# A change to a kernel

A Trainium2 kernel in Tile for eight cores. Each change is traced through the code before it is run; then its result is given, and at the end why.

## The inputs

From the reference program:

~~~python
kernel_name = 'mk_seq_postln_d1_jaxref_r8_dfd1be'
_drawn_inputs = setup_float32
def setup_float32(seed: int=0):
    np.random.seed(seed)
    _w = jnp.asarray
    def _L0_attn_setup():
        import jax, jax.numpy as jnp
        import numpy as np
        EPS = 1e-06
        def _rmsnorm(x, w):
            ms = jnp.mean(jnp.square(x), axis=-1, keepdims=True)
            return x * jax.lax.rsqrt(ms + EPS) * w
        key = jax.random.key(0)
        k1, k2, k3 = jax.random.split(key, 3)
        B, T, D = (4, 512, 128)
        d_inner = D
        x = jax.random.normal(k1, (B, T, D), dtype=jnp.float32)
        w_norm = jnp.ones((D,), dtype=jnp.float32)
        W_in = jax.random.normal(k2, (D, 3 * d_inner), dtype=jnp.float32) / np.sqrt(D)
        lambda_log = jnp.full((d_inner,), -0.5, dtype=jnp.float32)
        W_out = jax.random.normal(k3, (d_inner, D), dtype=jnp.float32) / np.sqrt(d_inner)
        return {'x': x, 'w_norm': w_norm, 'W_in': W_in, 'lambda_log': lambda_log, 'W_out': W_out}
    _L0_attn_in = _L0_attn_setup()
    def _L0_ffn_setup():
        import jax, jax.numpy as jnp
        import numpy as np
        HIDDEN = 128
        INTER = 256
        NUM_EXPERTS = 8
        TOPK = 2
        STD = 0.02
        key = jax.random.key(0)
        k1, k2, k3, k4 = jax.random.split(key, 4)
        return {'hidden_states': jax.random.normal(k1, (1, 256, HIDDEN), dtype=jnp.float32), 'w1': jax.random.normal(k2, (NUM_EXPERTS, 2 * INTER, HIDDEN), dtype=jnp.float32) * STD, 'w2': jax.random.normal(k3, (NUM_EXPERTS, HIDDEN, INTER), dtype=jnp.float32) * STD, 'router_w': jax.random.normal(k4, (NUM_EXPERTS, HIDDEN), dtype=jnp.float32) * STD}
    _L0_ffn_in = _L0_ffn_setup()
    _d = {'L0_attn_x': _L0_attn_in['x'], 'L0_attn_w_norm': _L0_attn_in['w_norm'], 'L0_attn_W_in': _L0_attn_in['W_in'], 'L0_attn_lambda_log': _L0_attn_in['lambda_log'], 'L0_attn_W_out': _L0_attn_in['W_out'], 'L0_ffn_w1': _L0_ffn_in['w1'], 'L0_ffn_w2': _L0_ffn_in['w2'], 'L0_ffn_router_w': _L0_ffn_in['router_w']}
    _x0 = _d['L0_attn_x']
    _d['L0_attn_x'] = jax.random.normal(jax.random.fold_in(jax.random.key(0), 1), (8, 1024, 128), dtype=_x0.dtype)
    del _x0
    return _d
def setup_float32(seed=0):
    import zlib
    import numpy as np
    out = dict(_drawn_inputs(seed))
    spreads = {'L0_attn_w_norm': (1.0, 0.6), 'L0_attn_lambda_log': (-0.5, 0.6)}
    factors = {'L0_ffn_w1': 8.0, 'L0_ffn_w2': 8.0, 'L0_ffn_router_w': 8.0}
    for name, (base, spread) in spreads.items():
        noise = np.random.default_rng([zlib.crc32(name.encode()), seed]).standard_normal(out[name].shape)
        drawn = base * np.exp(spread * noise) if base else spread * noise
        out[name] = jnp.asarray(drawn.astype(out[name].dtype))
    for name, factor in factors.items():
        out[name] = (out[name] * factor).astype(out[name].dtype)
    return out
def setup_inputs():
    return {k: jnp.asarray(v).astype(jnp.bfloat16) for k, v in setup_float32(0).items()}
~~~

## The kernel

This version passes the check below.

~~~python
import ml_dtypes
import numpy as np
import concourse.bass as bass
import concourse.tile as tile
from concourse import mybir
from concourse.libnrt import PhysicalAddress, get_dma_mask_from_physical, logical_to_physical_core_id
BF = mybir.dt.bfloat16
F32 = mybir.dt.float32
AF = mybir.ActivationFunctionType
OP = mybir.AluOpType
AX = mybir.AxisListType
ET = mybir.EngineType
NCH = 4
TC = 256
J = 2
P = 128
def input_shard_spec():
    return {"L0_attn_x": (("core_a", "core_b", "hbm"), None, None)}
def _route(arm, rank):
    node = getattr(arm.pa, "node_id", 0)
    tgt = int(logical_to_physical_core_id(arm.logical - rank, node))
    pa = PhysicalAddress.from_phys(tgt, node)
    return pa.pnc, pa.rid, get_dma_mask_from_physical(arm.pa.phys, tgt)
def _arrivals(arm):
    node = getattr(arm.pa, "node_id", 0)
    n = 0
    for r in range(1, 8):
        src = int(logical_to_physical_core_id(arm.logical + r, node))
        n += get_dma_mask_from_physical(src, arm.pa.phys).bit_count()
    return n
def kernel(tc, ins, outs):
    nc = tc.nc
    V, S, G, T = nc.vector, nc.scalar, nc.gpsimd, nc.tensor
    out = outs[0]
    x = ins["L0_attn_x"][0]
    PSUM = bass.MemoryType.PSUM
    cnp = np.zeros((P, P + J * 136), dtype=np.float32)
    cnp[:, :P] = np.eye(P)
    cnp[0, P:] = np.tile(np.concatenate([np.zeros(P), np.arange(8) * -4e-6]), J)
    cst_d = nc.inline_tensor(cnp.astype(ml_dtypes.bfloat16), name="cst_c")
    with (
        tc.tile_pool(name="const", bufs=1) as cst,
        tc.tile_pool(name="keep", bufs=NCH) as kp,
        tc.tile_pool(name="work", bufs=3) as wk,
        tc.tile_pool(name="sm", bufs=4) as sm,
        tc.tile_pool(name="dr", bufs=NCH, space=bass.MemoryType.DRAM) as dr,
        tc.tile_pool(name="psg", bufs=2, space=PSUM) as psg,
        tc.tile_pool(name="psy", bufs=2, space=PSUM) as psy,
        tc.tile_pool(name="pso", bufs=2, space=PSUM) as pso,
        tc.tile_pool(name="psm", bufs=2, space=PSUM) as psm,
    ):
        S.preload_act_table(AF.Gelu)
        xt = cst.tile([P, NCH, J, P], BF, name="xt")
        xv = x.rearrange("(c p j) d -> p c j d", c=NCH, p=P)
        cc_ = cst.tile([P, P + J * 136], BF, name="cc_")
        win = cst.tile([P, 384], BF, name="win")
        wn = cst.tile([P, 1], BF, name="wn")
        ll = cst.tile([P, 1], BF, name="ll")
        wout = cst.tile([P, P], BF, name="wout")
        rw = cst.tile([8, P], BF, name="rw")
        nc.sync.dma_start(xt[:, 0], xv[:, 0])
        nc.scalar.dma_start(cc_[:], cst_d[:, :])
        nc.sync.dma_start(wn[:], ins["L0_attn_w_norm"].rearrange("(p o) -> p o", o=1))
        nc.scalar.dma_start(win[:], ins["L0_attn_W_in"][:, :])
        nc.sync.dma_start(xt[:, 1:], xv[:, 1:])
        nc.scalar.dma_start(wout[:], ins["L0_attn_W_out"][:, :])
        nc.sync.dma_start(ll[:], ins["L0_attn_lambda_log"].rearrange("(p o) -> p o", o=1))
        nc.scalar.dma_start(rw[:], ins["L0_ffn_router_w"][:, :])
        w1n = cst.tile([P, 8, 4, P], BF, name="w1n")
        w2n = cst.tile([P, 8, 256], BF, name="w2n")
        w1v = ins["L0_ffn_w1"].rearrange("e (p b) d -> p e b d", p=P)
        w2v = ins["L0_ffn_w2"].rearrange("e h i -> h e i")
        for q in range(4):
            nc.sync.dma_start(w1n[:, 2 * q : 2 * q + 2], w1v[:, 2 * q : 2 * q + 2])
            if q % 2 == 0:
                nc.sync.dma_start(w2n[:, 2 * q : 2 * q + 4], w2v[:, 2 * q : 2 * q + 4])
        eye = cc_[:, :P]
        mhalf = cst.tile([P, J], F32, name="mhalf")
        G.memset(mhalf[:], -0.5)
        ones = cst.tile([1, P], BF, name="ones")
        G.memset(ones[:], 1.0)
        wins = cst.tile([P, 384], BF, name="wins")
        RX = cst.tile([P, 136], BF, name="RX")
        RXl = cst.tile([P, 8], BF, name="RXl")
        RH = cst.tile([P, 136], BF, name="RH")
        RHl = cst.tile([P, 8], BF, name="RHl")
        def setup_in():
            wnf = cst.tile([P, 1], F32, name="wnf")
            V.tensor_scalar(wnf[:], wn[:], float(np.sqrt(P)), None, OP.mult)
            V.tensor_scalar(wins[:], win[:], wnf[:], None, OP.mult)
        def setup_out():
            lt = cst.tile([P, 1], F32, name="lt")
            S.activation(lt[:], ll[:], AF.Tanh, scale=0.5)
            lq = cst.tile([P, 1], F32, name="lq")
            V.tensor_scalar(lq[:], lt[:], -0.125, -0.125, OP.mult, OP.add)
            V.tensor_scalar(RH[:, :P], wout[:], lq[:], None, OP.mult)
            V.tensor_scalar(RX[:, :P], eye, 2.0, None, OP.mult)
            rs = cst.tile([8, 1], F32, name="rws")
            V.tensor_reduce(rs[:], rw[:], axis=AX.X, op=OP.add)
            rm = cst.tile([8, 1], F32, name="rwm")
            V.tensor_scalar(rm[:], rs[:], 1.0 / P, None, OP.mult)
            rc = cst.tile([8, P], F32, name="rwc")
            V.tensor_scalar(rc[:], rw[:], rm[:], None, OP.subtract)
            hl = cst.tile([8, 2, P], BF, name="rwhl")
            V.tensor_copy(hl[:, 0], rc[:])
            V.tensor_tensor(hl[:, 1], rc[:], hl[:, 0], OP.subtract)
            pt = psm.tile([P, 16 + P], BF, name="rwp", tag="m")
            for i in range(2):
                T.transpose(pt[:, i * 8 : i * 8 + 8], hl[:, i], cc_[:8, :8])
            T.transpose(pt[:, 16:], RH[:, :P], eye)
            rT = cst.tile([P, 16 + P], BF, name="rT")
            V.tensor_copy(rT[:], pt[:])
            V.tensor_scalar(RX[:, P:], rT[:, 0:8], 2.0, None, OP.mult)
            V.tensor_scalar(RXl[:], rT[:, 8:16], 2.0, None, OP.mult)
            pw = psm.tile([P, 8], F32, name="pw", tag="m")
            T.matmul(pw[:], rT[:, 16:], rT[:, 0:8], start=True, stop=False)
            T.matmul(pw[:], rT[:, 16:], rT[:, 8:16], start=False, stop=True)
            V.tensor_copy(RH[:, P:], pw[:])
            V.tensor_tensor(RHl[:], pw[:], RH[:, P:], OP.subtract)
        WT = cst.tile([P, 8, 768], BF, name="WT")
        def weights(e):
            pw = psm.tile([P, 768], BF, name="pw", tag="m")
            for b in range(4):
                T.transpose(pw[:, b * P : (b + 1) * P], w1n[:, e, b], eye)
            for h in range(2):
                T.transpose(pw[:, 512 + h * P : 512 + (h + 1) * P], w2n[:, e, h * P : (h + 1) * P], eye)
            o1 = WT[:, e, 0:512].rearrange("d (p b) -> d p b", b=4)
            i1 = pw[:, 0:512].rearrange("d (b p) -> d p b", b=4)
            if e % 2 == 0:
                S.copy(o1, i1)
                V.tensor_copy(WT[:, e, 512:], pw[:, 512:])
            else:
                V.tensor_copy(o1, i1)
                S.copy(WT[:, e, 512:], pw[:, 512:])
        def w1T(e, gy, h):
            o = gy * 256 + h * P
            return WT[:, e, o : o + P]
        def w2T(e, h):
            return WT[:, e, 512 + h * P : 512 + (h + 1) * P]
        def inv_sqrt(dst, src, add):
            t = sm.tile([P, J], F32, name="isq")
            V.tensor_scalar(t[:], src, add, None, OP.add)
            G.tensor_tensor(dst, t[:], mhalf[:], OP.pow)
        recv = [cst.tile([P, 7, TC], BF, name=f"recv{c}") for c in range(NCH)]
        with tc.collective(
            replica_groups=[list(range(8))], shared_outs=[r[:] for r in recv], sems=NCH
        ) as cc:
            st = [dict() for _ in range(NCH)]
            def A1(c):
                ss = kp.tile([P, J], F32, name="ss")
                sq = wk.tile([P, J, P], BF, name="sq")
                S.activation(sq[:, 0], xt[:, c, 0], AF.Square, accum_out=ss[:, 0:1])
                V.scalar_tensor_tensor(sq[:, 1], xt[:, c, 1], 1.0, xt[:, c, 1], OP.mult, OP.mult, accum_out=ss[:, 1:2])
                rstd = kp.tile([P, J], F32, name="rstd")
                inv_sqrt(rstd[:], ss[:], P * 1e-6)
                st[c]["rstd"] = rstd
            def A2(c):
                rstd = st[c]["rstd"]
                xn = wk.tile([P, J, P], BF, name="xn")
                pt = psm.tile([P, 2, TC], BF, name="pt", tag="m")
                for j in range(J):
                    V.tensor_scalar(xn[:, j], xt[:, c, j], rstd[:, j : j + 1], None, OP.mult)
                    T.transpose(pt[:, 0, j * P : (j + 1) * P], xn[:, j], eye)
                for j in range(J):
                    T.transpose(pt[:, 1, j * P : (j + 1) * P], xt[:, c, j], eye)
                xnT = wk.tile([P, TC], BF, name="xnT")
                V.tensor_copy(xnT[:], pt[:, 0])
                rhs = xnT[:].rearrange("d (j p) -> d p j", j=J)
                pg = psg.tile([P, 2, TC], F32, name="pgA", tag="g")
                pv = psy.tile([P, TC], F32, name="pvA", tag="y")
                for k in range(3):
                    o = pv[:] if k == 2 else pg[:, k]
                    T.matmul(o.rearrange("e (p j) -> e p j", j=J), wins[:, k * P : (k + 1) * P], rhs,
                             start=k != 1, stop=k != 0)
                tg = wk.tile([P, 2, TC], F32, name="tg")
                S.activation(tg[:], pg[:], AF.Tanh, scale=0.5)
                gv = wk.tile([P, TC], F32, name="gv")
                S.activation(gv[:], pv[:], AF.Gelu)
                xT = kp.tile([P, TC], BF, name="xT")
                S.copy(xT[:], pt[:, 1])
                st[c].update(tg=tg, gv=gv, xT=xT)
            def A3(c):
                tg, gv = st[c]["tg"], st[c]["gv"]
                aa = kp.tile([P, TC], F32, name="aa")
                G.tensor_scalar(aa[:], tg[:, 0], 0.5, 0.5, OP.mult, OP.add)
                m1 = wk.tile([P, TC], F32, name="m1")
                V.scalar_tensor_tensor(m1[:], tg[:, 1], 1.0, gv[:], OP.add, OP.mult)
                un = kp.tile([P, TC], F32, name="un")
                V.scalar_tensor_tensor(un[:], tg[:, 0], -1.0, m1[:], OP.add, OP.mult)
                st[c].update(aa=aa, un=un)
            def B1(c):
                h = kp.tile([P, TC], BF, name="h")
                V.tensor_tensor_scan(h[:], st[c]["aa"][:], st[c]["un"][:],
                                     0.0 if c == 0 else st[c - 1]["h"][:, TC - 1 : TC], OP.mult, OP.add)
                st[c]["h"] = h
                pz = psm.tile([P, J, 136], F32, name="pz", tag="m")
                T.matmul(pz[:].rearrange("p j n -> p (j n)"), ones[:], cc_[0:1, P:], start=True, stop=False)
                hv = h[:].rearrange("e (p j) -> e j p", j=J)
                xT = st[c]["xT"]
                for j in range(J):
                    xl = xT[:, j * P : (j + 1) * P]
                    T.matmul(pz[:, j], xl, RX[:], start=False, stop=False)
                    T.matmul(pz[:, j, P:], xl, RXl[:], start=False, stop=False)
                for j in range(J):
                    T.matmul(pz[:, j], hv[:, j], RH[:], start=False, stop=False)
                    T.matmul(pz[:, j, P:], hv[:, j], RHl[:], start=False, stop=j == J - 1)
                st[c]["pz"] = pz
            def B2(c):
                pz = st[c]["pz"]
                bs = sm.tile([P, J, 6], F32, name="bs")
                mv = kp.tile([P, J, 2], F32, name="mv")
                for j in range(J):
                    V.bn_stats(bs[:, j], pz[:, j, :P])
                    V.bn_aggr(mv[:, j], bs[:, j])
                r1 = kp.tile([P, J], F32, name="r1")
                inv_sqrt(r1[:], mv[:, :, 1], 1e-5)
                st[c].update(mv=mv, r1=r1)
            def B3(c):
                pz, mv, r1 = st[c]["pz"], st[c]["mv"], st[c]["r1"]
                x1 = wk.tile([P, J, P], BF, name="x1")
                px = psm.tile([P, TC], BF, name="px", tag="m")
                for j in range(J):
                    V.tensor_scalar(x1[:, j], pz[:, j, :P], mv[:, j, 0:1], r1[:, j : j + 1], OP.subtract, OP.mult)
                    T.transpose(px[:, j * P : (j + 1) * P], x1[:, j], eye)
                l = kp.tile([P, J, 8], F32, name="l")
                V.tensor_tensor(l[:], pz[:, :, P:], r1[:].unsqueeze(2).broadcast_to([P, J, 8]), OP.mult)
                x1T = kp.tile([P, TC], BF, name="x1T")
                V.tensor_copy(x1T[:], px[:])
                st[c].update(x1T=x1T, l=l)
            def B4(c):
                l = st[c]["l"]
                bc = lambda t: t.broadcast_to([P, J, 8])
                m8 = sm.tile([P, J, 8], F32, name="m8")
                for j in range(J):
                    V.max(m8[:, j], l[:, j])
                z = sm.tile([P, J, 8], F32, name="z")
                V.tensor_tensor(z[:], l[:], bc(m8[:, :, 0:1]), OP.subtract)
                th = sm.tile([P, J, 8], F32, name="th")
                S.activation(th[:], z[:], AF.Tanh, scale=0.5)
                sel = kp.tile([P, J, 8], F32, name="sel")
                V.tensor_tensor(sel[:], l[:], bc(m8[:, :, 1:2]), OP.is_ge)
                st[c].update(th=th, sel=sel)
            def B5(c):
                th, sel = st[c]["th"], st[c]["sel"]
                den = sm.tile([P, J, 8], F32, name="den")
                V.tensor_scalar(den[:], th[:], -1.0, 1.0, OP.mult, OP.add)
                rden = sm.tile([P, J, 8], F32, name="rden")
                V.reciprocal(rden[:], den[:])
                ex = sm.tile([P, J, 8], F32, name="ex")
                V.scalar_tensor_tensor(ex[:], th[:], 1.0, rden[:], OP.add, OP.mult)
                sme = sm.tile([P, J], F32, name="sme")
                V.tensor_reduce(sme[:], ex[:], axis=AX.X, op=OP.add)
                rs = sm.tile([P, J], F32, name="rs")
                V.reciprocal(rs[:], sme[:])
                sx = sm.tile([P, J, 8], F32, name="sx")
                V.tensor_tensor(sx[:], sel[:], ex[:], OP.mult)
                cw = kp.tile([P, 8, J], BF, name="cw")
                V.tensor_tensor(cw[:].rearrange("p e j -> p j e"), sx[:], rs[:].unsqueeze(2).broadcast_to([P, J, 8]), OP.mult)
                st[c]["cw"] = cw
            def B6(c):
                cw = st[c]["cw"]
                pc = psm.tile([8 * J, P], BF, name="pc", tag="m")
                T.transpose(pc[:], cw[:].rearrange("p e j -> p (e j)"), eye)
                ct = sm.tile([8 * J, P], BF, name="ct")
                S.copy(ct[:], pc[:])
                cd = dr.tile([8 * J, P], BF, name="cd")
                nc.sync.dma_start(cd[:], ct[:])
                cbc = kp.tile([P, 8, TC], BF, name="cbc")
                nc.sync.dma_start(cbc[:].rearrange("p e t -> p (e t)"),
                                  cd[:].rearrange("a b -> (a b)").partition_broadcast(P))
                st[c]["cbc"] = cbc
            units = [(c, e) for c in range(NCH) for e in range(8)]
            us = [dict() for _ in units]
            def U_xs(i):
                c, e = units[i]
                x1T = st[c]["x1T"]
                xs = wk.tile([P, TC], BF, name="xs")
                if c == 0:
                    cb = psm.tile([P, TC], F32, name="cb", tag="m")
                    for j in range(J):
                        T.matmul(cb[:, j * P : (j + 1) * P], st[c]["cw"][:, e, j : j + 1].broadcast_to([P, P]), eye,
                                 start=j == 0, stop=j == J - 1)
                    V.tensor_tensor(xs[:], x1T[:], cb[:], OP.mult)
                elif e % 2:
                    G.tensor_tensor(xs[:], x1T[:], st[c]["cbc"][:, e], OP.mult)
                else:
                    V.tensor_tensor(xs[:], x1T[:], st[c]["cbc"][:, e], OP.mult)
                us[i]["xs"] = xs
            def U_g(i):
                c, e = units[i]
                pg = psg.tile([P, 2, TC], F32, name="pg", tag="g")
                for h in range(2):
                    T.matmul(pg[:, h], w1T(e, 0, h), st[c]["x1T"][:], start=h == 0, stop=h == 1)
                sg = wk.tile([P, 2, TC], BF, name="sg")
                S.activation(sg[:], pg[:], AF.Silu)
                us[i]["sg"] = sg
            def U_y(i):
                c, e = units[i]
                py = psy.tile([P, 2, TC], F32, name="py", tag="y")
                for h in range(2):
                    T.matmul(py[:, h], w1T(e, 1, h), us[i]["xs"][:], start=h == 0, stop=h == 1)
                us[i]["py"] = py
            def U_gg(i):
                gg = wk.tile([P, 2, TC], BF, name="gg")
                V.tensor_tensor(gg[:], us[i]["py"][:], us[i]["sg"][:], OP.mult)
                us[i]["gg"] = gg
            def U_o(i):
                c, e = units[i]
                gg = us[i]["gg"]
                if e == 0:
                    po = pso.tile([P, J, P], F32, name="po", tag="o")
                    st[c]["po"] = po
                    for j in range(J):
                        T.matmul(po[:, j], st[c]["x1T"][:, j * P : (j + 1) * P], eye, start=j == 0, stop=False)
                po = st[c]["po"]
                for j in range(J):
                    for h in range(2):
                        T.matmul(po[:, j], gg[:, h, j * P : (j + 1) * P], w2T(e, h),
                                 start=False, stop=(e == 7 and h == 1 and j == J - 1))
            def L1(c):
                po = st[c]["po"]
                bs = sm.tile([P, J, 6], F32, name="bs")
                mv = kp.tile([P, J, 2], F32, name="mv2")
                for j in range(J):
                    V.bn_stats(bs[:, j], po[:, j])
                    V.bn_aggr(mv[:, j], bs[:, j])
                r2 = kp.tile([P, J], F32, name="r2")
                inv_sqrt(r2[:], mv[:, :, 1], 1e-5)
                st[c].update(mv2=mv, r2=r2)
            def L2(c):
                po, mv, r2 = st[c]["po"], st[c]["mv2"], st[c]["r2"]
                ot = kp.tile([P, J, P], BF, name="ot")
                for j in range(J):
                    V.tensor_scalar(ot[:, j], po[:, j], mv[:, j, 0:1], r2[:, j : j + 1], OP.subtract, OP.mult)
                ov = out.rearrange("b (c p j) d -> c p b (j d)", c=NCH, p=P)[c]
                for arm in tc.SwitchCoreId([ET.Pool, ET.SP], n=128):
                    rank = arm.logical % 8
                    if rank:
                        pid, rid, mask = _route(arm, rank)
                        cc.remote_dma(
                            recv[c][:, rank - 1], ot[:].rearrange("p j d -> p (j d)"),
                            remote_sem=cc.sems[c], pid=pid, routing_id=rid, dma_engine_mask=mask,
                        )
                    else:
                        if c == 0:
                            cc.wait_entry_barrier(synchronizes=[recv[c][:]])
                        cc.wait_inc(cc.sems[c], _arrivals(arm), acquire=[recv[c][:]])
                        nc.sync.dma_start(ov[:, 0], ot[:].rearrange("p j d -> p (j d)"))
                        nc.sync.dma_start(ov[:, 1:], recv[c][:])
            A1(0)
            setup_in()
            for c in range(1, NCH):
                A1(c)
            A2(0)
            A3(0)
            setup_out()
            A2(1)
            B1(0)
            A3(1)
            A2(2)
            B2(0)
            A3(2)
            A2(3)
            A3(3)
            S.preload_act_table(AF.Silu)
            B3(0)
            weights(0)
            B4(0)
            weights(1)
            B5(0)
            B1(1)
            weights(2)
            B2(1)
            weights(3)
            B3(1)
            B4(1)
            weights(4)
            B5(1)
            B6(1)
            hooks = {}
            for c in range(NCH):
                b = 8 * c
                if c == 0:
                    hooks.setdefault(1, []).append(lambda: weights(5))
                    hooks.setdefault(2, []).append(lambda: weights(6))
                    hooks.setdefault(3, []).append(lambda: weights(7))
                if c + 2 < NCH:
                    for k, f in enumerate([B1, B2, B3, B4, B5, B6]):
                        hooks.setdefault(b + k + 1, []).append(lambda f=f, c=c: f(c + 2))
                hooks.setdefault(b + 10, []).append(lambda c=c: L1(c))
                hooks.setdefault(b + 11, []).append(lambda c=c: L2(c))
            N = len(units)
            U_xs(0)
            for i in range(N + 4):
                if i < N:
                    U_g(i)
                    if i + 1 < N:
                        U_xs(i + 1)
                    U_y(i)
                for f in hooks.get(i, []):
                    f()
                if 0 <= i - 1 < N:
                    U_gg(i - 1)
                    U_o(i - 1)
~~~

## The check

Each version is built for the chip and then run in the instruction-level simulator with its race detector on. The run must end, and the outputs must be finite and agree with the reference within bounds. A version can fail by a data race, a semaphore race, a deadlock, NaN or inf, wrong values, a read of memory that it has not written, or a refusal by the build. The simulator fills memory that was never written with NaN and refuses most reads of bytes that still belong to an earlier tile. Tile gives a tile its slot at its first write; tiles of one tag take their slots in the order in which the code first writes them, while other ready work may be reordered; a deadlock over slots is found when the kernel is built.

## Change 1, to the kernel above

~~~diff
--- before.py
+++ after.py
@@ -49,7 +49,6 @@
         tc.tile_pool(name="pso", bufs=2, space=PSUM) as pso,
         tc.tile_pool(name="psm", bufs=2, space=PSUM) as psm,
     ):
-        S.preload_act_table(AF.Gelu)
         xt = cst.tile([P, NCH, J, P], BF, name="xt")
         xv = x.rearrange("(c p j) d -> p c j d", c=NCH, p=P)
         cc_ = cst.tile([P, P + J * 136], BF, name="cc_")
@@ -60,126 +59,142 @@
         rw = cst.tile([8, P], BF, name="rw")
         nc.sync.dma_start(xt[:, 0], xv[:, 0])
         nc.scalar.dma_start(cc_[:], cst_d[:, :])
+        nc.sync.dma_start(win[:], ins["L0_attn_W_in"][:, :])
         nc.sync.dma_start(wn[:], ins["L0_attn_w_norm"].rearrange("(p o) -> p o", o=1))
-        nc.scalar.dma_start(win[:], ins["L0_attn_W_in"][:, :])
         nc.sync.dma_start(xt[:, 1:], xv[:, 1:])
-        nc.scalar.dma_start(wout[:], ins["L0_attn_W_out"][:, :])
+        nc.sync.dma_start(rw[:], ins["L0_ffn_router_w"][:, :])
         nc.sync.dma_start(ll[:], ins["L0_attn_lambda_log"].rearrange("(p o) -> p o", o=1))
-        nc.scalar.dma_start(rw[:], ins["L0_ffn_router_w"][:, :])
+        nc.sync.dma_start(wout[:], ins["L0_attn_W_out"][:, :])
         w1n = cst.tile([P, 8, 4, P], BF, name="w1n")
         w2n = cst.tile([P, 8, 256], BF, name="w2n")
-        w1v = ins["L0_ffn_w1"].rearrange("e (p b) d -> p e b d", p=P)
+        w1v = ins["L0_ffn_w1"].rearrange("e (b p) d -> p e b d", p=P)
         w2v = ins["L0_ffn_w2"].rearrange("e h i -> h e i")
         for q in range(4):
             nc.sync.dma_start(w1n[:, 2 * q : 2 * q + 2], w1v[:, 2 * q : 2 * q + 2])
             if q % 2 == 0:
                 nc.sync.dma_start(w2n[:, 2 * q : 2 * q + 4], w2v[:, 2 * q : 2 * q + 4])
         eye = cc_[:, :P]
-        mhalf = cst.tile([P, J], F32, name="mhalf")
-        G.memset(mhalf[:], -0.5)
         ones = cst.tile([1, P], BF, name="ones")
         G.memset(ones[:], 1.0)
+        mhalf = cst.tile([P, 8], F32, name="mhalf")
+        G.memset(mhalf[:], -0.5)
         wins = cst.tile([P, 384], BF, name="wins")
         RX = cst.tile([P, 136], BF, name="RX")
         RXl = cst.tile([P, 8], BF, name="RXl")
         RH = cst.tile([P, 136], BF, name="RH")
         RHl = cst.tile([P, 8], BF, name="RHl")
+        su = {}
         def setup_in():
             wnf = cst.tile([P, 1], F32, name="wnf")
             V.tensor_scalar(wnf[:], wn[:], float(np.sqrt(P)), None, OP.mult)
             V.tensor_scalar(wins[:], win[:], wnf[:], None, OP.mult)
-        def setup_out():
+        def setup_a():
+            G.tensor_scalar(RX[:, :P], eye, 2.0, None, OP.mult)
+            rj = cst.tile([8, P], F32, name="rwj")
+            rm = cst.tile([8, 1], F32, name="rwm")
+            S.activation(rj[:], rw[:], AF.Copy, scale=1.0 / P, accum_out=rm[:])
+            rc = cst.tile([8, P], F32, name="rwc")
+            G.tensor_scalar(rc[:], rw[:], rm[:], None, OP.subtract)
+            hl = cst.tile([8, 2, P], BF, name="rwhl")
+            G.tensor_copy(hl[:, 0], rc[:])
+            G.tensor_tensor(hl[:, 1], rc[:], hl[:, 0], OP.subtract)
             lt = cst.tile([P, 1], F32, name="lt")
             S.activation(lt[:], ll[:], AF.Tanh, scale=0.5)
             lq = cst.tile([P, 1], F32, name="lq")
             V.tensor_scalar(lq[:], lt[:], -0.125, -0.125, OP.mult, OP.add)
             V.tensor_scalar(RH[:, :P], wout[:], lq[:], None, OP.mult)
-            V.tensor_scalar(RX[:, :P], eye, 2.0, None, OP.mult)
-            rs = cst.tile([8, 1], F32, name="rws")
-            V.tensor_reduce(rs[:], rw[:], axis=AX.X, op=OP.add)
-            rm = cst.tile([8, 1], F32, name="rwm")
-            V.tensor_scalar(rm[:], rs[:], 1.0 / P, None, OP.mult)
-            rc = cst.tile([8, P], F32, name="rwc")
-            V.tensor_scalar(rc[:], rw[:], rm[:], None, OP.subtract)
-            hl = cst.tile([8, 2, P], BF, name="rwhl")
-            V.tensor_copy(hl[:, 0], rc[:])
-            V.tensor_tensor(hl[:, 1], rc[:], hl[:, 0], OP.subtract)
+            su["hl"] = hl
+        def setup_b():
+            hl = su["hl"]
             pt = psm.tile([P, 16 + P], BF, name="rwp", tag="m")
             for i in range(2):
                 T.transpose(pt[:, i * 8 : i * 8 + 8], hl[:, i], cc_[:8, :8])
             T.transpose(pt[:, 16:], RH[:, :P], eye)
             rT = cst.tile([P, 16 + P], BF, name="rT")
             V.tensor_copy(rT[:], pt[:])
-            V.tensor_scalar(RX[:, P:], rT[:, 0:8], 2.0, None, OP.mult)
-            V.tensor_scalar(RXl[:], rT[:, 8:16], 2.0, None, OP.mult)
+            su["rT"] = rT
+        def setup_c():
+            rT = su["rT"]
+            G.tensor_scalar(RX[:, P:], rT[:, 0:8], 2.0, None, OP.mult)
+            G.tensor_scalar(RXl[:], rT[:, 8:16], 2.0, None, OP.mult)
             pw = psm.tile([P, 8], F32, name="pw", tag="m")
             T.matmul(pw[:], rT[:, 16:], rT[:, 0:8], start=True, stop=False)
             T.matmul(pw[:], rT[:, 16:], rT[:, 8:16], start=False, stop=True)
             V.tensor_copy(RH[:, P:], pw[:])
             V.tensor_tensor(RHl[:], pw[:], RH[:, P:], OP.subtract)
         WT = cst.tile([P, 8, 768], BF, name="WT")
-        def weights(e):
+        def weights(e, eng=None):
             pw = psm.tile([P, 768], BF, name="pw", tag="m")
             for b in range(4):
                 T.transpose(pw[:, b * P : (b + 1) * P], w1n[:, e, b], eye)
             for h in range(2):
                 T.transpose(pw[:, 512 + h * P : 512 + (h + 1) * P], w2n[:, e, h * P : (h + 1) * P], eye)
-            o1 = WT[:, e, 0:512].rearrange("d (p b) -> d p b", b=4)
-            i1 = pw[:, 0:512].rearrange("d (b p) -> d p b", b=4)
-            if e % 2 == 0:
-                S.copy(o1, i1)
-                V.tensor_copy(WT[:, e, 512:], pw[:, 512:])
+            if eng is V:
+                V.tensor_copy(WT[:, e], pw[:])
             else:
-                V.tensor_copy(o1, i1)
-                S.copy(WT[:, e, 512:], pw[:, 512:])
+                S.copy(WT[:, e], pw[:])
         def w1T(e, gy, h):
             o = gy * 256 + h * P
             return WT[:, e, o : o + P]
         def w2T(e, h):
             return WT[:, e, 512 + h * P : 512 + (h + 1) * P]
         def inv_sqrt(dst, src, add):
-            t = sm.tile([P, J], F32, name="isq")
-            V.tensor_scalar(t[:], src, add, None, OP.add)
-            G.tensor_tensor(dst, t[:], mhalf[:], OP.pow)
+            sh = list(src.shape)
+            n = int(np.prod(sh[1:]))
+            t = sm.tile([P, n], F32, name="isq")
+            tv = t[:] if len(sh) == 2 else t[:].rearrange("p (c j) -> p c j", c=sh[1])
+            mv_ = mhalf[:, :n] if len(sh) == 2 else mhalf[:, :n].rearrange("p (c j) -> p c j", c=sh[1])
+            G.tensor_scalar(tv, src, add, None, OP.add)
+            G.tensor_tensor(dst, tv, mv_, OP.pow)
         recv = [cst.tile([P, 7, TC], BF, name=f"recv{c}") for c in range(NCH)]
         with tc.collective(
             replica_groups=[list(range(8))], shared_outs=[r[:] for r in recv], sems=NCH
         ) as cc:
             st = [dict() for _ in range(NCH)]
-            def A1(c):
-                ss = kp.tile([P, J], F32, name="ss")
-                sq = wk.tile([P, J, P], BF, name="sq")
-                S.activation(sq[:, 0], xt[:, c, 0], AF.Square, accum_out=ss[:, 0:1])
-                V.scalar_tensor_tensor(sq[:, 1], xt[:, c, 1], 1.0, xt[:, c, 1], OP.mult, OP.mult, accum_out=ss[:, 1:2])
-                rstd = kp.tile([P, J], F32, name="rstd")
-                inv_sqrt(rstd[:], ss[:], P * 1e-6)
-                st[c]["rstd"] = rstd
-            def A2(c):
-                rstd = st[c]["rstd"]
-                xn = wk.tile([P, J, P], BF, name="xn")
+            ss_ = cst.tile([P, NCH, J], F32, name="ss_")
+            rstd_ = cst.tile([P, NCH, J], F32, name="rstd_")
+            def sumsq(c, eng):
+                for j in range(J):
+                    sq = wk.tile([P, P], BF, name="sq")
+                    if eng is V:
+                        V.scalar_tensor_tensor(sq[:], xt[:, c, j], 1.0, xt[:, c, j], OP.mult, OP.mult,
+                                               accum_out=ss_[:, c, j : j + 1])
+                    else:
+                        S.activation(sq[:], xt[:, c, j], AF.Square, accum_out=ss_[:, c, j : j + 1])
+            def rst(c, n=1):
+                inv_sqrt(rstd_[:, c : c + n], ss_[:, c : c + n], P * 1e-6)
+            def xnorm(c, eng):
+                xn = kp.tile([P, J, P], BF, name="xn")
+                for j in range(J):
+                    eng.tensor_scalar(xn[:, j], xt[:, c, j], rstd_[:, c, j : j + 1], None, OP.mult)
+                st[c]["xn"] = xn
+            def xtr(c):
                 pt = psm.tile([P, 2, TC], BF, name="pt", tag="m")
                 for j in range(J):
-                    V.tensor_scalar(xn[:, j], xt[:, c, j], rstd[:, j : j + 1], None, OP.mult)
-                    T.transpose(pt[:, 0, j * P : (j + 1) * P], xn[:, j], eye)
+                    T.transpose(pt[:, 0, j * P : (j + 1) * P], st[c]["xn"][:, j], eye)
                 for j in range(J):
                     T.transpose(pt[:, 1, j * P : (j + 1) * P], xt[:, c, j], eye)
-                xnT = wk.tile([P, TC], BF, name="xnT")
+                xnT = kp.tile([P, TC], BF, name="xnT")
                 V.tensor_copy(xnT[:], pt[:, 0])
-                rhs = xnT[:].rearrange("d (j p) -> d p j", j=J)
+                st[c].update(xnT=xnT, pt=pt)
+            def proj(c):
+                rhs = st[c]["xnT"][:].rearrange("d (j p) -> d p j", j=J)
                 pg = psg.tile([P, 2, TC], F32, name="pgA", tag="g")
                 pv = psy.tile([P, TC], F32, name="pvA", tag="y")
                 for k in range(3):
                     o = pv[:] if k == 2 else pg[:, k]
                     T.matmul(o.rearrange("e (p j) -> e p j", j=J), wins[:, k * P : (k + 1) * P], rhs,
                              start=k != 1, stop=k != 0)
-                tg = wk.tile([P, 2, TC], F32, name="tg")
+                tg = kp.tile([P, 2, TC], F32, name="tg")
                 S.activation(tg[:], pg[:], AF.Tanh, scale=0.5)
-                gv = wk.tile([P, TC], F32, name="gv")
+                gv = kp.tile([P, TC], F32, name="gv")
                 S.activation(gv[:], pv[:], AF.Gelu)
+                st[c].update(tg=tg, gv=gv)
+            def xTcopy(c):
                 xT = kp.tile([P, TC], BF, name="xT")
-                S.copy(xT[:], pt[:, 1])
-                st[c].update(tg=tg, gv=gv, xT=xT)
-            def A3(c):
+                S.copy(xT[:], st[c]["pt"][:, 1])
+                st[c]["xT"] = xT
+            def gates(c):
                 tg, gv = st[c]["tg"], st[c]["gv"]
                 aa = kp.tile([P, TC], F32, name="aa")
                 G.tensor_scalar(aa[:], tg[:, 0], 0.5, 0.5, OP.mult, OP.add)
@@ -188,60 +203,75 @@
                 un = kp.tile([P, TC], F32, name="un")
                 V.scalar_tensor_tensor(un[:], tg[:, 0], -1.0, m1[:], OP.add, OP.mult)
                 st[c].update(aa=aa, un=un)
-            def B1(c):
+            def B_scan(c):
                 h = kp.tile([P, TC], BF, name="h")
                 V.tensor_tensor_scan(h[:], st[c]["aa"][:], st[c]["un"][:],
                                      0.0 if c == 0 else st[c - 1]["h"][:, TC - 1 : TC], OP.mult, OP.add)
                 st[c]["h"] = h
+            def B_zx(c):
                 pz = psm.tile([P, J, 136], F32, name="pz", tag="m")
                 T.matmul(pz[:].rearrange("p j n -> p (j n)"), ones[:], cc_[0:1, P:], start=True, stop=False)
-                hv = h[:].rearrange("e (p j) -> e j p", j=J)
-                xT = st[c]["xT"]
-                for j in range(J):
-                    xl = xT[:, j * P : (j + 1) * P]
+                for j in range(J):
+                    xl = st[c]["xT"][:, j * P : (j + 1) * P]
                     T.matmul(pz[:, j], xl, RX[:], start=False, stop=False)
                     T.matmul(pz[:, j, P:], xl, RXl[:], start=False, stop=False)
+                st[c]["pz"] = pz
+            def B_z(c):
+                pz = st[c]["pz"]
+                hv = st[c]["h"][:].rearrange("e (p j) -> e j p", j=J)
                 for j in range(J):
                     T.matmul(pz[:, j], hv[:, j], RH[:], start=False, stop=False)
                     T.matmul(pz[:, j, P:], hv[:, j], RHl[:], start=False, stop=j == J - 1)
-                st[c]["pz"] = pz
-            def B2(c):
-                pz = st[c]["pz"]
+            def ln(c, src, k):
                 bs = sm.tile([P, J, 6], F32, name="bs")
-                mv = kp.tile([P, J, 2], F32, name="mv")
-                for j in range(J):
-                    V.bn_stats(bs[:, j], pz[:, j, :P])
+                mv = kp.tile([P, J, 2], F32, name="mv" + k)
+                for j in range(J):
+                    V.bn_stats(bs[:, j], src[:, j, :P])
+                for j in range(J):
                     V.bn_aggr(mv[:, j], bs[:, j])
-                r1 = kp.tile([P, J], F32, name="r1")
-                inv_sqrt(r1[:], mv[:, :, 1], 1e-5)
-                st[c].update(mv=mv, r1=r1)
-            def B3(c):
-                pz, mv, r1 = st[c]["pz"], st[c]["mv"], st[c]["r1"]
-                x1 = wk.tile([P, J, P], BF, name="x1")
+                r = kp.tile([P, J], F32, name="r" + k)
+                inv_sqrt(r[:], mv[:, :, 1], 1e-5)
+                st[c].update({"mv" + k: mv, "r" + k: r})
+            def norm(c, src, k, dst, engs):
+                mv, r = st[c]["mv" + k], st[c]["r" + k]
+                if S in engs:
+                    nm = sm.tile([P, J], F32, name="nm")
+                    V.scalar_tensor_tensor(nm[:], mv[:, :, 0], -1.0, r[:], OP.mult, OP.mult)
+                for j in range(J):
+                    if engs[j] is S:
+                        S.activation(dst[:, j], src[:, j, :P], AF.Identity, scale=r[:, j : j + 1], bias=nm[:, j : j + 1])
+                    else:
+                        V.tensor_scalar(dst[:, j], src[:, j, :P], mv[:, j, 0:1], r[:, j : j + 1], OP.subtract, OP.mult)
+            def B_ln(c):
+                ln(c, st[c]["pz"], "1")
+            def B_norm(c):
+                x1 = kp.tile([P, J, P], BF, name="x1")
+                l = kp.tile([P, J, 8], F32, name="l")
+                norm(c, st[c]["pz"], "1", x1, [S, V] if c == 0 else [S, S])
+                V.tensor_tensor(l[:], st[c]["pz"][:, :, P:], st[c]["r1"][:].unsqueeze(2).broadcast_to([P, J, 8]), OP.mult)
+                st[c].update(x1=x1, l=l)
+            def B_x1T(c):
                 px = psm.tile([P, TC], BF, name="px", tag="m")
                 for j in range(J):
-                    V.tensor_scalar(x1[:, j], pz[:, j, :P], mv[:, j, 0:1], r1[:, j : j + 1], OP.subtract, OP.mult)
-                    T.transpose(px[:, j * P : (j + 1) * P], x1[:, j], eye)
-                l = kp.tile([P, J, 8], F32, name="l")
-                V.tensor_tensor(l[:], pz[:, :, P:], r1[:].unsqueeze(2).broadcast_to([P, J, 8]), OP.mult)
+                    T.transpose(px[:, j * P : (j + 1) * P], st[c]["x1"][:, j], eye)
                 x1T = kp.tile([P, TC], BF, name="x1T")
                 V.tensor_copy(x1T[:], px[:])
-                st[c].update(x1T=x1T, l=l)
-            def B4(c):
+                st[c]["x1T"] = x1T
+            bc = lambda t: t.broadcast_to([P, J, 8])
+            def B_r1(c):
                 l = st[c]["l"]
-                bc = lambda t: t.broadcast_to([P, J, 8])
-                m8 = sm.tile([P, J, 8], F32, name="m8")
+                m8 = kp.tile([P, J, 8], F32, name="m8")
                 for j in range(J):
                     V.max(m8[:, j], l[:, j])
                 z = sm.tile([P, J, 8], F32, name="z")
                 V.tensor_tensor(z[:], l[:], bc(m8[:, :, 0:1]), OP.subtract)
-                th = sm.tile([P, J, 8], F32, name="th")
+                th = kp.tile([P, J, 8], F32, name="th")
                 S.activation(th[:], z[:], AF.Tanh, scale=0.5)
-                sel = kp.tile([P, J, 8], F32, name="sel")
+                st[c].update(th=th, m8=m8)
+            def B_r2(c):
+                th, l, m8 = st[c]["th"], st[c]["l"], st[c]["m8"]
+                sel = sm.tile([P, J, 8], F32, name="sel")
                 V.tensor_tensor(sel[:], l[:], bc(m8[:, :, 1:2]), OP.is_ge)
-                st[c].update(th=th, sel=sel)
-            def B5(c):
-                th, sel = st[c]["th"], st[c]["sel"]
                 den = sm.tile([P, J, 8], F32, name="den")
                 V.tensor_scalar(den[:], th[:], -1.0, 1.0, OP.mult, OP.add)
                 rden = sm.tile([P, J, 8], F32, name="rden")
@@ -257,10 +287,9 @@
                 cw = kp.tile([P, 8, J], BF, name="cw")
                 V.tensor_tensor(cw[:].rearrange("p e j -> p j e"), sx[:], rs[:].unsqueeze(2).broadcast_to([P, J, 8]), OP.mult)
                 st[c]["cw"] = cw
-            def B6(c):
-                cw = st[c]["cw"]
+            def B_ct(c):
                 pc = psm.tile([8 * J, P], BF, name="pc", tag="m")
-                T.transpose(pc[:], cw[:].rearrange("p e j -> p (e j)"), eye)
+                T.transpose(pc[:], st[c]["cw"][:].rearrange("p e j -> p (e j)"), eye)
                 ct = sm.tile([8 * J, P], BF, name="ct")
                 S.copy(ct[:], pc[:])
                 cd = dr.tile([8 * J, P], BF, name="cd")
@@ -270,6 +299,7 @@
                                   cd[:].rearrange("a b -> (a b)").partition_broadcast(P))
                 st[c]["cbc"] = cbc
             units = [(c, e) for c in range(NCH) for e in range(8)]
+            N = len(units)
             us = [dict() for _ in units]
             def U_xs(i):
                 c, e = units[i]
@@ -281,17 +311,15 @@
                         T.matmul(cb[:, j * P : (j + 1) * P], st[c]["cw"][:, e, j : j + 1].broadcast_to([P, P]), eye,
                                  start=j == 0, stop=j == J - 1)
                     V.tensor_tensor(xs[:], x1T[:], cb[:], OP.mult)
-                elif e % 2:
+                else:
                     G.tensor_tensor(xs[:], x1T[:], st[c]["cbc"][:, e], OP.mult)
-                else:
-                    V.tensor_tensor(xs[:], x1T[:], st[c]["cbc"][:, e], OP.mult)
                 us[i]["xs"] = xs
             def U_g(i):
                 c, e = units[i]
                 pg = psg.tile([P, 2, TC], F32, name="pg", tag="g")
                 for h in range(2):
                     T.matmul(pg[:, h], w1T(e, 0, h), st[c]["x1T"][:], start=h == 0, stop=h == 1)
-                sg = wk.tile([P, 2, TC], BF, name="sg")
+                sg = wk.tile([P, 2, TC], BF, name="sg", bufs=4)
                 S.activation(sg[:], pg[:], AF.Silu)
                 us[i]["sg"] = sg
             def U_y(i):
@@ -299,10 +327,8 @@
                 py = psy.tile([P, 2, TC], F32, name="py", tag="y")
                 for h in range(2):
                     T.matmul(py[:, h], w1T(e, 1, h), us[i]["xs"][:], start=h == 0, stop=h == 1)
-                us[i]["py"] = py
-            def U_gg(i):
                 gg = wk.tile([P, 2, TC], BF, name="gg")
-                V.tensor_tensor(gg[:], us[i]["py"][:], us[i]["sg"][:], OP.mult)
+                V.tensor_tensor(gg[:], py[:], us[i]["sg"][:], OP.mult)
                 us[i]["gg"] = gg
             def U_o(i):
                 c, e = units[i]
@@ -317,21 +343,14 @@
                     for h in range(2):
                         T.matmul(po[:, j], gg[:, h, j * P : (j + 1) * P], w2T(e, h),
                                  start=False, stop=(e == 7 and h == 1 and j == J - 1))
-            def L1(c):
-                po = st[c]["po"]
-                bs = sm.tile([P, J, 6], F32, name="bs")
-                mv = kp.tile([P, J, 2], F32, name="mv2")
-                for j in range(J):
-                    V.bn_stats(bs[:, j], po[:, j])
-                    V.bn_aggr(mv[:, j], bs[:, j])
-                r2 = kp.tile([P, J], F32, name="r2")
-                inv_sqrt(r2[:], mv[:, :, 1], 1e-5)
-                st[c].update(mv2=mv, r2=r2)
-            def L2(c):
-                po, mv, r2 = st[c]["po"], st[c]["mv2"], st[c]["r2"]
+            def L_ln(c):
+                ln(c, st[c]["po"], "2")
+            def L_norm(c):
                 ot = kp.tile([P, J, P], BF, name="ot")
-                for j in range(J):
-                    V.tensor_scalar(ot[:, j], po[:, j], mv[:, j, 0:1], r2[:, j : j + 1], OP.subtract, OP.mult)
+                norm(c, st[c]["po"], "2", ot, [S, V] if c == NCH - 1 else [S, S])
+                st[c]["ot"] = ot
+            def L_send(c):
+                ot = st[c]["ot"]
                 ov = out.rearrange("b (c p j) d -> c p b (j d)", c=NCH, p=P)[c]
                 for arm in tc.SwitchCoreId([ET.Pool, ET.SP], n=128):
                     rank = arm.logical % 8
@@ -347,58 +366,82 @@
                         cc.wait_inc(cc.sems[c], _arrivals(arm), acquire=[recv[c][:]])
                         nc.sync.dma_start(ov[:, 0], ot[:].rearrange("p j d -> p (j d)"))
                         nc.sync.dma_start(ov[:, 1:], recv[c][:])
-            A1(0)
-            setup_in()
-            for c in range(1, NCH):
-                A1(c)
-            A2(0)
-            A3(0)
-            setup_out()
-            A2(1)
-            B1(0)
-            A3(1)
-            A2(2)
-            B2(0)
-            A3(2)
-            A2(3)
-            A3(3)
-            S.preload_act_table(AF.Silu)
-            B3(0)
-            weights(0)
-            B4(0)
-            weights(1)
-            B5(0)
-            B1(1)
-            weights(2)
-            B2(1)
-            weights(3)
-            B3(1)
-            B4(1)
-            weights(4)
-            B5(1)
-            B6(1)
-            hooks = {}
-            for c in range(NCH):
-                b = 8 * c
-                if c == 0:
-                    hooks.setdefault(1, []).append(lambda: weights(5))
-                    hooks.setdefault(2, []).append(lambda: weights(6))
-                    hooks.setdefault(3, []).append(lambda: weights(7))
-                if c + 2 < NCH:
-                    for k, f in enumerate([B1, B2, B3, B4, B5, B6]):
-                        hooks.setdefault(b + k + 1, []).append(lambda f=f, c=c: f(c + 2))
-                hooks.setdefault(b + 10, []).append(lambda c=c: L1(c))
-                hooks.setdefault(b + 11, []).append(lambda c=c: L2(c))
-            N = len(units)
-            U_xs(0)
-            for i in range(N + 4):
-                if i < N:
-                    U_g(i)
-                    if i + 1 < N:
-                        U_xs(i + 1)
-                    U_y(i)
-                for f in hooks.get(i, []):
-                    f()
-                if 0 <= i - 1 < N:
-                    U_gg(i - 1)
-                    U_o(i - 1)
+            with tc.manual_schedule(engines={ET.PE, ET.Activation, ET.DVE, ET.Pool}):
+                S.preload_act_table(AF.Gelu)
+                sumsq(0, V)
+                rst(0)
+                setup_in()
+                xnorm(0, V)
+                xtr(0)
+                proj(0)
+                sumsq(1, V)
+                rst(1)
+                xTcopy(0)
+                setup_a()
+                gates(0)
+                B_scan(0)
+                xnorm(1, V)
+                xtr(1)
+                setup_b()
+                setup_c()
+                sumsq(2, S)
+                sumsq(3, S)
+                rst(2, 2)
+                B_zx(0)
+                B_z(0)
+                proj(1)
+                B_ln(0)
+                xTcopy(1)
+                gates(1)
+                xnorm(2, G)
+                xnorm(3, G)
+                B_norm(0)
+                xtr(2)
+                B_x1T(0)
+                B_r1(0)
+                proj(2)
+                xTcopy(2)
+                weights(0)
+                B_r2(0)
+                xtr(3)
+                proj(3)
+                xTcopy(3)
+                U_xs(0)
+                weights(1)
+                S.preload_act_table(AF.Silu)
+                U_g(0)
+                U_xs(1)
+                U_g(1)
+                weights(2)
+                hooks = [[] for _ in range(N + 8)]
+                def hook(i, f, *a):
+                    hooks[i].append((f, a))
+                BS = [B_scan, B_zx, B_z, B_ln, B_norm, B_x1T, B_r1, B_r2, B_ct]
+                for q in range(5):
+                    hook(q, weights, q + 3, V if q == 1 else None)
+                for k, (f, d) in enumerate([(B_scan, 0), (B_zx, 0), (B_z, 0), (B_ln, 1), (B_norm, 2), (B_x1T, 2), (B_r1, 2), (B_r2, 3), (B_ct, 3)]):
+                    hook(d, f, 1)
+                hook(4, gates, 2)
+                hook(5, gates, 3)
+                for c in range(2, NCH):
+                    b = 8 * (c - 2) + 6
+                    for f, d in [(B_scan, 0), (B_zx, 1), (B_z, 1), (B_ln, 2), (B_norm, 3), (B_x1T, 4), (B_r1, 4), (B_r2, 5), (B_ct, 6)]:
+                        hook(b + d, f, c)
+                for c in range(NCH):
+                    hook(8 * c + 9, L_ln, c)
+                    hook(8 * c + 10, L_norm, c)
+                    hook(8 * c + 11, L_send, c)
+                for i in range(N + 4):
+                    if i + 2 < N:
+                        if units[i + 2][0] == 0:
+                            U_xs(i + 2)
+                    if i < N:
+                        U_y(i)
+                        if i + 2 < N:
+                            U_g(i + 2)
+                            if units[i + 2][0] != 0:
+                                U_xs(i + 2)
+                    for f, a in hooks[i]:
+                        f(*a)
+                    if 0 <= i - 1 < N:
+                        U_o(i - 1)
~~~

### Trace

1. The diff in order:
   - The Gelu preload moves into the scheduled block.
   - `win`, `wout` and `rw` load from `nc.sync`.
   - `w1v` becomes `(b p)`.
   - `mhalf` grows to 8 columns.
   - `setup_out` splits into `setup_a/b/c`, with work moved to G and S.
   - `weights` does one plain copy of `pw` into `WT[:, e]`.
   - `inv_sqrt` runs wholly on G and takes 3-D views.
   - A1..A3 become `sumsq`, `rst`, `xnorm`, `xtr`, `proj`, `xTcopy`, `gates`, with `ss_` and `rstd_` shared.
   - B1..B6 become nine functions; `norm` may use S.
   - `sg` gets `bufs=4`; `U_gg` merges into `U_y`.
   - L2 splits into `L_norm` and `L_send`.
   - The driver runs under `tc.manual_schedule` for PE, Activation, DVE and Pool, with new hooks.

2. Is `w1` still laid out as `w1T` expects? Partition p of block b now holds row b*128+p. Its transpose fills `pw` columns b*128..b*128+127, so column equals row: block 0 gives rows 0-127, block 3 rows 384-511. `WT` column o = gy*256+h*128 then picks the same rows as before. `w2` columns 512-767 come across in the same copy. The layout agrees.

3. Setup operands. `S.activation(rj, rw, AF.Copy, scale=1.0/P, accum_out=rm)` sums rw/128, which is the mean. G reads `eye`, `rw`, `rm`, `rc`, `hl` and `rT`, all SBUF; no G operand is PSUM. `RX[:, :P]` is written in `setup_a`; `RX[:, P:]` and `RXl` in `setup_c`. Both precede `B_zx(0)`. `RH[:, :P]` is written before the transpose in `setup_b`. Every first read has its writer.

4. `inv_sqrt` shapes. `rst(0)`: src [128,1,2], n=2, `t` viewed c=1. `rst(2,2)`: src [128,2,2], n=4, `mhalf[:, :4]` viewed c=2. `ln`: src `mv[:, :, 1]` is [128,2], the 2-D branch. The widest need is 4 of 8 columns. `ss_` columns for c=2,3 come from `sumsq(2,S)` and `sumsq(3,S)`, issued before `rst(2, 2)`. Closed.

5. `norm` on S: `AF.Identity` with scale r and bias `nm` = -mean*r gives r*x - mean*r, which equals (x-mean)*r. The Trainium skill states ACTIVATE as func(scale*in+bias) with per-partition pointers allowed, and ScalarE may read PSUM. `ln` stores "mv1","r1","mv2","r2", and the readers use those keys. Could S reading `pz` and V reading the same bank for `l` collide? Tile serializes same-bank pairs of two engines within a tensor, and nothing printed removes its semaphores. No fault follows.

6. Can the fixed order starve tag "m" of its 2 slots? Live tiles in program order:
   - `xtr(0)`: {pt0}; `xTcopy(0)` frees it.
   - `xtr(1)`: {pt1}; `setup_b`: {pt1, rwp}, rwp freed by `rT`; `setup_c`: {pt1, pw}, pw freed by `RHl`.
   - `B_zx(0)`: {pt1, pz0}; `xTcopy(1)` leaves {pz0}; `B_norm(0)` leaves none.
   - `xtr(2)`: {pt2}; `B_x1T(0)`: {pt2, px}, px freed; `xTcopy(2)` frees pt2.
   - `weights(0)` alone, then pt3 until `xTcopy(3)`, then cb and pw in turn.

   The maximum is 2. Strict rotation would put `pw` on pt1's slot and form a cycle with `proj(1)`, but slots are taken from a free pool, and rwp's slot is free by then. The question closes on that allocation.

7. Tag "m" in the loop. Trip i=0: cb for unit 2, weights(3), then pz1. Trip 1: pz1 held, cb3 comes and goes, pw(4) comes and goes, `B_ln(1)`. Trip 2: cb4, pw(5), `B_norm(1)` frees pz1, then px. Chunk 2: pz2 from i=7 to i=9, with no weights left (the last is at i=4) and no cb (the last `U_xs` of chunk 0 is at i=5). Chunk 3: pz3 from 15 to 17. Two slots suffice.

8. Other tags:
   - `xs`, 3 slots: at i=0 `U_xs(2)` makes {0,1,2} live; at i=1 xs0 was already read by `U_y(0)`.
   - `sg`, 4 slots: at most three live.
   - `gg(i)` lives from trip i to `U_o(i)` at trip i+1, two at most in 3 slots.
   - "g" and "y" hold a tile only until its own activation or multiply.
   - `po(c)` lives from 8c+1 to `L_norm` at 8c+10, overlapping `po(c+1)` only from 8c+9: two of two, and the third arrives at 8c+17.

   Each slot wait points to an earlier instruction.

9. PSUM size: `pz` is 2*136*4 = 1088 bytes, `pw` 1536, `pg` and `py` 2048. Four pools of two banks make eight, unchanged. SBUF growth is a few kilobytes a partition against a total far below capacity.

10. Are hooks early enough for readers?
    - `U_g(i+2)` at i=1 needs weights(3), hooked at 0; at i=5 it needs weights(7), hooked at 4.
    - Unit 8 is reached at i=6: x1T(1) at 2, cbc(1) at 3.
    - Unit 16 at i=14: `B_ct(2)` at 12. Unit 24 at i=22: `B_ct(3)` at 20.
    - gates(2) at 4 and gates(3) at 5 precede scans at 6 and 14.
    - `U_o(31)` runs at i=32, `L_ln(3)` at 33, `L_norm(3)` at 34, `L_send(3)` at 35, the last of range(36).

    Nothing is dropped or read before it is written.

11. PSUM accumulation in `pz`: the ones matmul with start=True covers all 272 columns, so later matmuls add. Splitting `B_zx` from `B_z` puts no other matmul between. `hv` comes from `h`, written by `B_scan` first. The group stays intact.

12. Collective. Rank 0 waits on Pool or SP in `L_send`; the senders do not need rank 0's later work, so a stalled Pool there does not close a cycle. Each chunk keeps its own `cc.sems[c]`, count and `recv[c]`, and `ot` has four slots for four chunks. How `manual_schedule` orders the two-engine switch is not printed.

13. Activation tables: the Gelus of `proj(0..3)` all precede the Silu preload, and Silu follows it. Tanh also ran on both sides before. No function is displaced.

14. Weighing: the riskiest new access is `pw` in `setup_c` while pt1 is still held, closed by rwp's release at `V.tensor_copy(rT[:], pt[:])`. Values, operands and hook order close. The remaining doubt is a builder rule on the fixed order or on an operand form. The forecast is a pass.

Verdict before the run: it passes the check (chance of passing: 80 in 100).

### Result

The version passed the check.

## Why change 1 passed

A near version read memory that it had not written, or went out of bounds:

~~~text
concourse.bass_interp.WorkerFailure: Worker process crashed during simulation: 1 (exit code 1), 2 (exit code 1), 3 (exit code 1), 4 (exit code 1), 5 (exit code 1), 6 (exit code 1), 7 (exit code 1), 8 (exit code 1)
Worker 1 raised RuntimeError: Attempt to read data for sbuf tensor WT_152 (id: 22) accessed memory that's uninitialized
(The other workers' errors are in this exception's `raised`, and on stderr.)
~~~

From that version to this one:

~~~diff
--- before.py
+++ after.py
@@ -413,14 +413,11 @@
                 U_xs(1)
                 U_g(1)
+                weights(2)
                 hooks = [[] for _ in range(N + 8)]
                 def hook(i, f, *a):
                     hooks[i].append((f, a))
                 BS = [B_scan, B_zx, B_z, B_ln, B_norm, B_x1T, B_r1, B_r2, B_ct]
-                hook(0, weights, 2, None)
-                hook(1, weights, 3, V)
-                hook(2, weights, 4, None)
-                hook(3, weights, 5, None)
-                hook(4, weights, 6, None)
-                hook(5, weights, 7, None)
+                for q in range(5):
+                    hook(q, weights, q + 3, V if q == 1 else None)
                 for k, (f, d) in enumerate([(B_scan, 0), (B_zx, 0), (B_z, 0), (B_ln, 1), (B_norm, 2), (B_x1T, 2), (B_r1, 2), (B_r2, 3), (B_ct, 3)]):
                     hook(d, f, 1)
~~~

It could most easily have broken where `U_g` reads `WT`. In trip i the loop issues `U_g(i + 2)` before `for f, a in hooks[i]`, so weights for unit i+2 must be issued by trip i-1 at the latest. The printed order meets this: `weights(0)`, `weights(1)` and `weights(2)` stand before the loop. Then `hook(q, weights, q + 3, V if q == 1 else None)` issues expert 3 in trip 0, for `U_g(3)` in trip 1, and so on to expert 7 in trip 4, for `U_g(7)` in trip 5.

The near version had `hook(0, weights, 2, None)` and no earlier `weights(2)`. Trip 0 therefore issued `U_g(2)`, whose matmuls read `w1T(2, 0, h)`, before the copy into `WT[:, 2]`. Each later hook was one trip late in the same way. Its message, "Attempt to read data for sbuf tensor WT_152 ... uninitialized", names that tile; the expert is not named, and expert 2 is likely, as the first such read. The rule comes from the code and the message: a read issued before the first write of its bytes has no write to depend on, so it finds bytes never written, as here, or in a reused slot bytes that still belong to an earlier tile.

On a chip. No chip run of this version is shown, and a pass in the simulator leaves that open.

The trace in hindsight. The forecast was right. Step 10 decided it with "at i=1 needs weights(3), hooked at 0", and its recounts hold: expert 7 at trip 4, `B_ct(3)` at 20, `L_send(3)` at 35. It left out trip 0, where `U_g(2)` needs `weights(2)` from before the loop, the place where the near version likely failed; step 14 ranked `pw` in `setup_c` as riskiest instead.

Step 12 is false where "Rank 0 waits on Pool or SP" lets the count stall Pool: `cc.wait_inc` as written executes nothing and holds no engine; later accesses to `recv[c]` wait for the count, here the store `nc.sync.dma_start(ov[:, 1:], recv[c][:])`. Step 12 also left open how `manual_schedule` orders the switch, and step 14 a builder rule; the pass settles both for the checker. Step 6's slot count, at most two, stands on recount.

To carry over. When a software-pipelined loop runs its consumer ahead of its hooks in each trip, check for the first trips that every producer was issued in an earlier trip or before the loop, starting with trip 0.
